# A change to a kernel

A Trainium2 kernel in raw Bass. Each change is traced through the code before it is run; then its result is given, and at the end why.

## The inputs

The reference program's inputs, by name, type and shape:

~~~text
x: float32 [8, 512, 2048]
itok_B_4_50: int32 [8]
itok_B_0_23: int32 [8]
L0_cond_A: float32 [64, 2048, 16]
L0_cond_B: float32 [64, 16, 2048]
L1_cond_W: float32 [2048, 2048]
L1_cond_b: float32 [2048]
L1_cond_lora_As: float32 [32, 2048, 16]
L1_cond_lora_Bs: float32 [32, 16, 2048]
~~~

## The kernel

This version passes the check below.

~~~python
from contextlib import ExitStack
import concourse.bass as bass
from concourse import mybir
F32 = mybir.dt.float32
F32R = mybir.dt.float32r
I32 = mybir.dt.int32
ALU = mybir.AluOpType
ACT = mybir.ActivationFunctionType
P = 128
NB = 8
T = 512
D = 2048
C = D // P
R = 16
SCALE1 = 32.0 / R
DMA = 16
GROUPS = NB // 2
PRODUCTS = 7
H = C // 2
CH = H // 2
PER_GROUP = PRODUCTS * H
STEPS = GROUPS * PER_GROUP
W_BLOCKS = [((0, 0), (1, 1)), ((0, 0), (0, 1)), ((0, 0), None), ((1, 0), (0, 0)),
            ((0, 1), (1, 1)), ((1, 1), None), ((1, 0), (1, 1))]
W_SIGN = [ALU.add, ALU.add, None, ALU.subtract, ALU.subtract, None, ALU.add]
SUMMED = [0, 1, 3, 4, 6]
STAGED = [0, 1, 2, 5, 6]
STREAMED = [1, 2, 5, 6]
RANKED = [3, 4, 5, 6]
W_ONES, W_TWOS, W_PARTS = 3, 2, 2
X_PARTS = 6
BANKS = 4
X_LOAD_AT = (0, 1, 3, 5)
X_SUM_AT = (2, 4, 5, 6)
X_SPLIT_AT = (2, 4, 7, 7)
IMAGE = 32
def where(s):
    g, rest = divmod(s, PER_GROUP)
    return (g, *divmod(rest, H))
def turn(n):
    return 2 * (n // 2) + 1 - n % 2
def background(s):
    if s >= STEPS:
        return []
    g, i, o = where(s)
    if g:
        places = (0, 2, 4, 5)
        return [IMAGE + 16 * g + 4 * i + places.index(o)] if i < 4 and o in places else []
    if 1 <= s <= 16:
        return [2 * s - 2, 2 * s - 1]
    if 19 <= s <= 22:
        return [IMAGE + 2 * (s - 19), IMAGE + 2 * (s - 19) + 1]
    return [IMAGE + 8 + s - 24] if 24 <= s <= 31 else []
def chunk(z):
    return (None, z) if z < IMAGE else (turn((z - IMAGE) // 8), (z - IMAGE) % 8)
def streamed(z):
    n, k = chunk(z)
    return n is None or (k < 4) == (n % 2 == 1)
STEP_OF = {z: s for s in range(STEPS) for z in background(s)}
STREAM = {z: y for y, z in enumerate(z for z in sorted(STEP_OF) if streamed(z))}
CHUNK_OF_STREAM = {y: z for z, y in STREAM.items()}
FIRST = {STEP_OF[IMAGE + 8 * turn(n)]: n for n in range(NB)}
LAST = {STEP_OF[IMAGE + 8 * turn(n) + 7]: n for n in range(NB)}
IMAGE_LAST = {STEP_OF[8 * j + 7]: j for j in range(4)}
RANK_SPLIT = {(2, 7): 3, (4, 0): 4, (5, 0): 5, (6, 0): 6}
def has_sum(s):
    return 0 <= s < STEPS and where(s)[1] in SUMMED
def sums_before(s):
    return sum(has_sum(t) for t in range(s))
def rank_number(g, i):
    return len(RANKED) * g + RANKED.index(i)
def staged_number(p, r):
    g, i = divmod(p, PRODUCTS)
    return CH * (len(STAGED) * g + STAGED.index(i)) + r
def loads_in_slot(p, r):
    g, i = divmod(p, PRODUCTS)
    return 2 * (len(STREAMED) * g + STREAMED.index(i)) + r // 2
def last_staged(p, r):
    q = CH * p + r - 2
    while q // CH % PRODUCTS not in STAGED:
        q -= CH
    return q
def build(nc, x, ids0, ids1, a0, a0_down, b0, w, w_rows, bias, a1, b1, mask, images, out):
    with ExitStack() as ctx:
        def sb(name, shape, dt, stack=ctx):
            return stack.enter_context(nc.sbuf_tensor(name, shape, dt))
        def bank(name):
            return ctx.enter_context(nc.psum_tensor(name, [P, T], F32))
        def sem(name):
            return ctx.enter_context(nc.semaphore(name))
        resident = [sb(f"resident{k}", [P, H, T], F32) for k in range(2)]
        x_stage = [sb(f"x_stage{k}", [P, 2, T], F32) for k in range(2)]
        w_one = [sb(f"w_one{k}", [P, H, P], F32) for k in range(W_ONES)]
        w_two = [sb(f"w_two{k}", [P, H, P], F32) for k in range(W_TWOS)]
        w_hi = [sb(f"w_hi{k}", [P, H, P], F32R) for k in range(W_PARTS)]
        w_lo = [sb(f"w_lo{k}", [P, H, P], F32R) for k in range(W_PARTS)]
        bg_raw = [sb(f"bg_raw{k}", [P, 2, T], F32) for k in range(2)]
        bg_hi = [sb(f"bg_hi{k}", [P, 2, T], F32R) for k in range(2)]
        bg_lo = [sb(f"bg_lo{k}", [P, 2, T], F32R) for k in range(2)]
        down_raw = [sb(f"down_raw{k}", [P, C, R], F32) for k in range(2)]
        down = sb("down", [P, C, 4, 2, R], F32R)
        bias_sb = sb("bias_sb", [P, C], F32)
        ids_sb = sb("ids_sb", [1, 2, NB], I32)
        sums = [sb(f"sums{k}", [P, H, T], F32) for k in range(2)]
        x_hi = [sb(f"x_hi{k}", [P, 2, T], F32R) for k in range(4)]
        x_lo = [sb(f"x_lo{k}", [P, 2, T], F32R) for k in range(4)]
        with ExitStack() as early:
            a0_raw = sb("a0_raw", [P, NB, C, R], F32, early)
            a1_raw = sb("a1_raw", [P, NB, C, R], F32, early)
            sb("first_tiles", [P, 2, T], F32, early)
            a0_hi = sb("a0_hi", [P, C, NB, R], F32R, early)
            a0_lo = sb("a0_lo", [P, C, NB, R], F32R, early)
            a0_rows = sb("a0_rows", [P, D // 2], F32, early)
            b1_rows = sb("b1_rows", [P, D // 2], F32, early)
            image = sb("image", [P, T], F32, early)
            mask_sb = sb("mask_sb", [P, P], F32, early)
            across = sb("across", [P, P], F32, early)
        for k in (4, 5):
            x_hi.append(sb(f"x_hi{k}", [P, 2, T], F32R))
            x_lo.append(sb(f"x_lo{k}", [P, 2, T], F32R))
        sums.append(sb("sums2", [P, H, T], F32))
        rank_raw = sb("rank_raw", [96, D // 2], F32)
        rank_w = sb("rank_w", [96, D // 2], F32R)
        rank_x = [sb(f"rank_x{k}", [96, T], F32R) for k in range(2)]
        rank_sum = sb("rank_sum", [2 * R, T], F32)
        a1_cols = sums[1][:, CH:H, :].rearrange("p o t -> p (o t)")
        acc = [bank(f"acc{k}") for k in range(BANKS)]
        down_ps = bank("down_ps")
        image_ps = [bank(f"image_ps{k}") for k in range(2)]
        ids_loaded = sem("ids_loaded")
        bias_loaded = sem("bias_loaded")
        adapters_loaded = sem("adapters_loaded")
        mask_loaded = sem("mask_loaded")
        rows_loaded = sem("rows_loaded")
        a1_ready = sem("a1_ready")
        across_done = sem("across_done")
        across_ready = sem("across_ready")
        a0_hi_ready = sem("a0_hi_ready")
        a0_ready = sem("a0_ready")
        image_done = sem("image_done")
        image_ready = sem("image_ready")
        image_stored = sem("image_stored")
        w_one_loaded = [sem(f"w_one_loaded{k}") for k in range(W_ONES)]
        w_two_loaded = [sem(f"w_two_loaded{k}") for k in range(W_TWOS)]
        w_summed = sem("w_summed")
        w_hi_ready = sem("w_hi_ready")
        w_ready = sem("w_ready")
        resident_loaded = [[sem(f"resident_loaded{k}_{r}") for r in range(CH)] for k in range(2)]
        x_loaded = [sem(f"x_loaded{k}") for k in range(2)]
        x_summed = sem("x_summed")
        x_hi_ready = sem("x_hi_ready")
        x_ready = sem("x_ready")
        x_used = sem("x_used")
        step_done = sem("step_done")
        first_added = sem("first_added")
        bank_free = sem("bank_free")
        sum_loaded = [sem(f"sum_loaded{o}") for o in range(H)]
        out_stored = [sem(f"out_stored{o}") for o in range(H)]
        bg_loaded = [sem(f"bg_loaded{k}") for k in range(2)]
        bg_hi_ready = sem("bg_hi_ready")
        bg_ready = sem("bg_ready")
        bg_used = sem("bg_used")
        down_loaded = sem("down_loaded")
        down_hi_ready = sem("down_hi_ready")
        down_ready = sem("down_ready")
        down_copied = sem("down_copied")
        down_added = sem("down_added")
        rank_x_hi_ready = sem("rank_x_hi_ready")
        rank_x_ready = sem("rank_x_ready")
        rank_loaded = sem("rank_loaded")
        rank_hi_ready = sem("rank_hi_ready")
        rank_ready = sem("rank_ready")
        rank_done = sem("rank_done")
        block = ctx.enter_context(nc.Block())
        def f32(ap):
            return ap.bitcast(F32)
        def x_chunk(n, k, r):
            return x[n][:, H * k + 2 * r:H * k + 2 * r + 2, :]
        def x_source(p, r):
            i = p % PRODUCTS
            if i in STAGED:
                return x_stage[r % 2][:, :, :]
            return resident[1 if i == 3 else 0][:, 2 * r:2 * r + 2, :]
        def bg_source(z):
            n, k = chunk(z)
            if streamed(z):
                return bg_raw[STREAM[z] % 2][:, :, :]
            return resident[n % 2][:, 2 * (k % 4):2 * (k % 4) + 2, :]
        def rank_side(i):
            return (0 if i in (5, 6) else 1), (1 if i in (4, 5) else 0)
        @block.sync
        def _(sp):
            def load_w(s):
                g, i, o = where(s)
                one, two = W_BLOCKS[i]
                if s >= W_ONES:
                    sp.wait_ge(w_ready, s - W_ONES + 1)
                source = w[H * one[1] + o][:, H * one[0]:H * (one[0] + 1), :]
                sp.dma_start(w_one[s % W_ONES][:, :, :], source).then_inc(w_one_loaded[s % W_ONES], DMA)
                if two:
                    k = sums_before(s)
                    if k >= W_TWOS:
                        sp.wait_ge(w_summed, k - W_TWOS + 1)
                    sp.dma_start(w_two[k % W_TWOS][:, :, :], w[H * two[1] + o][:, H * two[0]:H * (two[0] + 1), :])\
                      .then_inc(w_two_loaded[k % W_TWOS], DMA)
            def load_resident(g, k, r):
                if g:
                    sp.wait_ge(x_summed, staged_number(PRODUCTS * (g - 1) + 5 + k, r) + 1)
                sp.dma_start(resident[k][:, 2 * r:2 * r + 2, :], x_chunk(2 * g + k, k, r))\
                  .then_inc(resident_loaded[k][r], DMA)
            def load_x(p, r):
                g, i = divmod(p, PRODUCTS)
                if i not in STREAMED:
                    return
                sp.wait_ge(x_ready, last_staged(p, r) + 1)
                source = x_chunk(2 * g + 1, 0, r) if i < 3 else x_chunk(2 * g, 1, r)
                sp.dma_start(x_stage[r % 2][:, :, :], source).then_inc(x_loaded[r % 2], DMA)
            def load_bg(z):
                if not streamed(z):
                    return
                y = STREAM[z]
                if y >= 2:
                    sp.wait_ge(bg_ready, CHUNK_OF_STREAM[y - 2] + 1)
                n, k = chunk(z)
                source = w_rows[k // 8][:, 2 * (k % 8):2 * (k % 8) + 2, :] if n is None \
                    else x_chunk(n, 1 - n % 2, k % 4)
                sp.dma_start(bg_raw[y % 2][:, :, :], source).then_inc(bg_loaded[y % 2], DMA)
            def load_sum(s):
                g, i, o = where(s)
                if i == 2:
                    if g:
                        sp.wait_ge(out_stored[o], DMA * (4 * g - 1))
                    elif o >= 2:
                        sp.wait_ge(image_done, 4)
                    sp.dma_start(sums[2][:, o, :], x[2 * g + 1][:, o, :]).then_inc(sum_loaded[o], DMA)
                if i == 4:
                    sp.wait_ge(out_stored[o], DMA * (4 * g + 1))
                    sp.dma_start(sums[2][:, o, :], x[2 * g][:, H + o, :]).then_inc(sum_loaded[o], DMA)
            def store(s):
                g, i, o = where(s)
                if i not in RANKED:
                    return
                side, half = rank_side(i)
                k = rank_number(g, i)
                sp.wait_ge(bank_free, s + 1)
                if k:
                    sp.wait_ge(out_stored[o], DMA * k)
                sp.dma_start(out[C * (2 * g + side) + H * half + o], sums[(2, 1, 2, 0)[i - 3]][:, o, :])\
                  .then_inc(out_stored[o], DMA)
            def adapter(layer, n, table):
                a = sp.value_load(ids_sb[0:1, layer, n:n + 1], min_val=0, max_val=table.shape[0] - 1)
                return table[bass.ds(a, 1)]
            def load_down(n):
                if turn(n):
                    sp.wait_ge(down_ready, turn(n))
                sp.dma_start(down_raw[0][:, :, :], adapter(0, n, b0).rearrange("u p c r -> (u p) c r"))\
                  .then_inc(down_loaded, DMA)
                sp.dma_start(down_raw[1][:, :, :], adapter(1, n, a1).rearrange("u p c r -> (u p) c r"))\
                  .then_inc(down_loaded, DMA)
            def load_rank(g, i):
                side, half = rank_side(i)
                n, cols = 2 * g + side, slice(D // 2 * half, D // 2 * (half + 1))
                if rank_number(g, i):
                    sp.wait_ge(rank_ready, rank_number(g, i))
                sp.wait_ge(image_stored, DMA * 4)
                up = adapter(1, n, b1).rearrange("u r d -> (u r) d")[:, cols]
                for row in range(0, 96, 2 * R):
                    sp.dma_start(rank_raw[row:row + R, :], images[R * n:R * (n + 1), cols]).then_inc(rank_loaded, DMA)
                    sp.dma_start(rank_raw[row + R:row + 2 * R, :], up).then_inc(rank_loaded, DMA)
            def load_rows(half):
                if half:
                    sp.wait_ge(image_ready, 2)
                cols = slice(D // 2 * half, D // 2 * (half + 1))
                for n in range(NB):
                    rows = slice(R * n, R * (n + 1))
                    sp.dma_start(a0_rows[rows, :], adapter(0, n, a0).rearrange("u r d -> (u r) d")[:, cols])\
                      .then_inc(rows_loaded, DMA)
                    sp.dma_start(b1_rows[rows, :], adapter(1, n, b1).rearrange("u r d -> (u r) d")[:, cols])\
                      .then_inc(rows_loaded, DMA)
            sp.dma_start(ids_sb[:, 0, :], ids0).then_inc(ids_loaded, DMA)
            sp.dma_start(ids_sb[:, 1, :], ids1).then_inc(ids_loaded, DMA)
            load_w(0)
            for r in range(CH):
                for k in range(2):
                    load_resident(0, k, r)
            load_w(1)
            sp.wait_ge(ids_loaded, 2 * DMA)
            for n in range(NB):
                sp.dma_start(a0_raw[:, n, :, :], adapter(0, n, a0_down).rearrange("u p c r -> (u p) c r"))\
                  .then_inc(adapters_loaded, DMA)
                sp.dma_start(a1_raw[:, n, :, :], adapter(1, n, a1).rearrange("u p c r -> (u p) c r"))\
                  .then_inc(adapters_loaded, DMA)
            sp.dma_start(mask_sb[:, :], mask).then_inc(mask_loaded, DMA)
            for z in background(1):
                load_bg(z)
            load_w(2)
            load_rows(0)
            sp.dma_start(bias_sb[:, :], bias).then_inc(bias_loaded, DMA)
            for s in range(STEPS):
                g, i, o = where(s)
                p = PRODUCTS * g + i
                if s + W_ONES < STEPS:
                    load_w(s + W_ONES)
                if o in X_LOAD_AT and p + 1 < PRODUCTS * GROUPS:
                    load_x(p + 1, X_LOAD_AT.index(o))
                if g + 1 < GROUPS and i == 5 and o < CH:
                    load_resident(g + 1, 0, o)
                if g + 1 < GROUPS and i == 6 and o < 2:
                    load_resident(g + 1, 1, 2 * o)
                    load_resident(g + 1, 1, 2 * o + 1)
                if s >= 2:
                    store(s - 2)
                for z in background(s + 2):
                    load_bg(z)
                if s + 2 < STEPS:
                    load_sum(s + 2)
                if s - 2 in IMAGE_LAST:
                    j = IMAGE_LAST[s - 2]
                    sp.wait_ge(image_ready, j + 1)
                    sp.dma_start(images[:, T * j:T * (j + 1)], image[:, :]).then_inc(image_stored, DMA)
                    if j == 1:
                        load_rows(1)
                if s + 4 in FIRST:
                    load_down(FIRST[s + 4])
                if i + 1 in RANKED and o == 3:
                    load_rank(g, i + 1)
            for s in (STEPS - 2, STEPS - 1):
                store(s)
            for o in range(H):
                sp.wait_ge(out_stored[o], DMA * 4 * GROUPS)
        @block.tensor
        def _(pe):
            def multiply_chunk(z):
                pe.wait_ge(bg_ready, z + 1)
                n, k = chunk(z)
                hi, lo = bg_hi[z % 2], bg_lo[z % 2]
                if n is None:
                    j, k = divmod(k, 8)
                    ps = image_ps[j % 2]
                    if k == 0 and j >= 2:
                        pe.wait_ge(image_ready, j - 1)
                    if z == 0:
                        pe.wait_ge(a0_ready, 1)
                    for u in range(2):
                        c = 2 * k + u
                        wa = [t[:, c, :, :].rearrange("p n r -> p (n r)") for t in (a0_hi, a0_lo)]
                        pe.matmul(ps[:, :], wa[0], hi[:, u, :], start=(c == 0), stop=False)
                        pe.matmul(ps[:, :], wa[1], hi[:, u, :], start=False, stop=False)
                        mm = pe.matmul(ps[:, :], wa[0], lo[:, u, :], start=False, stop=False)
                    mm.then_inc(bg_used, 1)
                    if k == 7:
                        pe.wait_ge(across_ready, 1)
                        pe.wait_ge(rows_loaded, 2 * NB * DMA * (j // 2 + 1))
                        pe.matmul(ps[:, :], across[:, :], b1_rows[:, T * (j % 2):T * (j % 2 + 1)],
                                  start=False, stop=True).then_inc(image_done, 1)
                    return
                if k == 0:
                    pe.wait_ge(down_ready, turn(n) + 1)
                    if turn(n):
                        pe.wait_ge(down_added, turn(n))
                for u in range(2):
                    c = 2 * k + u
                    weights = down[:, c, :, :, :].rearrange("p h l r -> p (h l r)")
                    pe.matmul(down_ps[:, :], weights, hi[:, u, :], start=(c == 0), stop=False)
                    mm = pe.matmul(down_ps[:, :], weights, lo[:, u, :], start=False, stop=(c == C - 1))
                mm.then_inc(bg_used, 1)
            def add_rank(s):
                g, i, o = where(s)
                if i not in RANKED:
                    return
                side, half = rank_side(i)
                if o == 0:
                    pe.wait_ge(rank_ready, rank_number(g, i) + 1)
                    pe.wait_ge(rank_x_ready, turn(2 * g + side) + 1)
                if i != 6:
                    pe.wait_ge(first_added, 24 * g + 8 * (i - 3) + o + 1)
                pe.matmul(acc[s % BANKS][:, :], rank_w[:, P * o:P * (o + 1)], rank_x[side][:, :],
                          start=False, stop=True, skip_group_check=True).then_inc(rank_done, 1)
            def step(s):
                g, i, o = where(s)
                p = PRODUCTS * g + i
                ps, ws = acc[s % BANKS], s % W_PARTS
                zs = background(s)
                if s >= BANKS:
                    pe.wait_ge(bank_free, s - BANKS + 1)
                pe.wait_ge(w_ready, s + 1)
                for c in range(H):
                    q = CH * p + c // 2
                    if o == 0 and c % 2 == 0:
                        pe.wait_ge(x_ready, q + 1)
                    hi, lo = x_hi[q % X_PARTS][:, c % 2, :], x_lo[q % X_PARTS][:, c % 2, :]
                    pe.matmul(ps[:, :], w_hi[ws][:, c, :], hi, start=(c == 0), stop=False)
                    pe.matmul(ps[:, :], w_hi[ws][:, c, :], lo, start=False, stop=False)
                    mm = pe.matmul(ps[:, :], w_lo[ws][:, c, :], hi, start=False, stop=(c == H - 1))
                    if o == H - 1 and c in (1, 3):
                        mm.then_inc(x_used, 1)
                    if c == H - 1:
                        mm.then_inc(step_done, 1)
                    if c == 1 and len(zs) > 0:
                        multiply_chunk(zs[0])
                    if c == 3 and s >= 1:
                        add_rank(s - 1)
                    if c == 5 and len(zs) > 1:
                        multiply_chunk(zs[1])
            step(0)
            pe.wait_ge(adapters_loaded, 2 * NB * DMA)
            pe.wait_ge(a1_ready, 1)
            for c in range(C):
                mm = pe.matmul(down_ps[:, 0:P], a1_cols[:, P * c:P * (c + 1)], a0_raw[:, :, c, :], start=(c == 0), stop=(c == C - 1))
            mm.then_inc(across_done, 1)
            for s in range(1, STEPS):
                step(s)
            add_rank(STEPS - 1)
        @block.scalar
        def _(act):
            def split_w(s):
                g, i, o = where(s)
                if has_sum(s):
                    act.wait_ge(w_summed, sums_before(s) + 1)
                else:
                    act.wait_ge(w_one_loaded[s % W_ONES], DMA * (s // W_ONES + 1))
                if s >= W_PARTS:
                    act.wait_ge(step_done, s - W_PARTS + 1)
                act.activation(w_hi[s % W_PARTS][:, :, :], w_one[s % W_ONES][:, :, :], ACT.Copy).then_inc(w_hi_ready, 1)
            def split_x(p, r):
                i, q = p % PRODUCTS, CH * p + r
                if i in STAGED:
                    act.wait_ge(x_summed, staged_number(p, r) + 1)
                else:
                    act.wait_ge(resident_loaded[1 if i == 3 else 0][r], DMA * (p // PRODUCTS + 1))
                if q >= X_PARTS:
                    before, part = divmod(q - X_PARTS, CH)
                    if part < 2:
                        act.wait_ge(x_used, 2 * before + part + 1)
                    else:
                        act.wait_ge(step_done, H * (before + 1))
                if q in (4, 5):
                    act.wait_ge(across_done, 1)
                    act.wait_ge(a0_ready, 1)
                act.activation(x_hi[q % X_PARTS][:, :, :], x_source(p, r), ACT.Copy).then_inc(x_hi_ready, 1)
            def split_bg(z):
                n, k = chunk(z)
                if streamed(z):
                    act.wait_ge(bg_loaded[STREAM[z] % 2], DMA * (STREAM[z] // 2 + 1))
                else:
                    act.wait_ge(resident_loaded[n % 2][k % 4], DMA * (n // 2 + 1))
                if z >= 2:
                    act.wait_ge(bg_used, z - 1)
                act.activation(bg_hi[z % 2][:, :, :], bg_source(z), ACT.Copy).then_inc(bg_hi_ready, 1)
            def split_down(n):
                act.wait_ge(down_loaded, 2 * DMA * (turn(n) + 1))
                if turn(n):
                    act.wait_ge(down_added, turn(n))
                act.activation(down[:, :, 0, 0, :], down_raw[0][:, :, :], ACT.Copy)
                act.activation(down[:, :, 0, 1, :], down_raw[1][:, :, :], ACT.Copy, scale=SCALE1).then_inc(down_hi_ready, 1)
            def copy_down(n):
                act.wait_ge(bg_used, IMAGE + 8 * (turn(n) + 1))
                if turn(n) == 0:
                    act.wait_ge(image_stored, 4 * DMA)
                else:
                    act.wait_ge(rank_x_ready, turn(n))
                act.activation(rank_sum[:, :], down_ps[2 * R:4 * R, :], ACT.Copy).then_inc(down_copied, 1)
            def split_rank_x(n):
                act.wait_ge(down_added, turn(n) + 1)
                if n >= 2:
                    act.wait_ge(rank_done, 32 * (n // 2) - (0 if n % 2 == 0 else 16))
                act.activation(rank_x[n % 2][0:2 * R, :], rank_sum[:, :], ACT.Copy)
                act.activation(rank_x[n % 2][2 * R:4 * R, :], rank_sum[:, :], ACT.Copy).then_inc(rank_x_hi_ready, 1)
            def split_rank(g, i):
                m = rank_number(g, i)
                act.wait_ge(rank_loaded, 6 * DMA * (m + 1))
                if m:
                    act.wait_ge(rank_done, H * m)
                act.activation(rank_w[:, :], rank_raw[:, :], ACT.Copy).then_inc(rank_hi_ready, 1)
            split_w(0)
            for r in range(CH):
                split_x(0, r)
            act.wait_ge(adapters_loaded, 2 * NB * DMA)
            act.activation(a1_cols.rearrange("p (c n r) -> p c n r", c=C, n=NB),
                           a1_raw[:, :, :, :].rearrange("p n c r -> p c n r"), ACT.Copy).then_inc(a1_ready, 1)
            act.activation(a0_hi[:, :, :, :], a0_raw[:, :, :, :].rearrange("p n c r -> p c n r"), ACT.Copy)\
               .then_inc(a0_hi_ready, 1)
            for s in range(STEPS):
                g, i, o = where(s)
                p = PRODUCTS * g + i
                if s + 1 < STEPS:
                    split_w(s + 1)
                if o in X_SPLIT_AT[:2] and p + 1 < PRODUCTS * GROUPS:
                    split_x(p + 1, X_SPLIT_AT.index(o))
                if s - 1 in LAST:
                    copy_down(LAST[s - 1])
                for z in background(s + 1):
                    split_bg(z)
                if s - 1 in LAST:
                    split_rank_x(LAST[s - 1])
                if s + 1 in FIRST:
                    split_down(FIRST[s + 1])
                if (i, o) in RANK_SPLIT:
                    split_rank(g, RANK_SPLIT[i, o])
                if o == X_SPLIT_AT[2] and p + 1 < PRODUCTS * GROUPS:
                    split_x(p + 1, 2)
                    split_x(p + 1, 3)
        @block.vector
        def _(dve):
            def sum_w(s):
                if not has_sum(s):
                    return
                k, one = sums_before(s), w_one[s % W_ONES][:, :, :]
                dve.wait_ge(w_one_loaded[s % W_ONES], DMA * (s // W_ONES + 1))
                dve.wait_ge(w_two_loaded[k % W_TWOS], DMA * (k // W_TWOS + 1))
                dve.tensor_tensor(one, one, w_two[k % W_TWOS][:, :, :], W_SIGN[where(s)[1]]).then_inc(w_summed, 1)
            def split_w(s):
                dve.wait_ge(w_hi_ready, s + 1)
                dve.tensor_tensor(w_lo[s % W_PARTS][:, :, :], w_one[s % W_ONES][:, :, :],
                                  f32(w_hi[s % W_PARTS][:, :, :]), ALU.subtract).then_inc(w_ready, 1)
            def sum_x(p, r):
                g, i = divmod(p, PRODUCTS)
                if i not in STAGED:
                    return
                stage, cs = x_stage[r % 2][:, :, :], slice(2 * r, 2 * r + 2)
                if i == 0:
                    for k in range(2):
                        dve.wait_ge(resident_loaded[k][r], DMA * (g + 1))
                    if CH * p + r >= 2:
                        dve.wait_ge(x_ready, last_staged(p, r) + 1)
                    dve.tensor_tensor(stage, resident[0][:, cs, :], resident[1][:, cs, :], ALU.add).then_inc(x_summed, 1)
                    return
                dve.wait_ge(x_loaded[r % 2], DMA * (loads_in_slot(p, r) + 1))
                dve.tensor_tensor(stage, stage, resident[1 if i in (2, 6) else 0][:, cs, :],
                                  ALU.subtract if i in (1, 6) else ALU.add).then_inc(x_summed, 1)
            def split_x(p, r):
                q = CH * p + r
                dve.wait_ge(x_hi_ready, q + 1)
                dve.tensor_tensor(x_lo[q % X_PARTS][:, :, :], x_source(p, r),
                                  f32(x_hi[q % X_PARTS][:, :, :]), ALU.subtract).then_inc(x_ready, 1)
            def split_bg(z):
                dve.wait_ge(bg_hi_ready, z + 1)
                dve.tensor_tensor(bg_lo[z % 2][:, :, :], bg_source(z), f32(bg_hi[z % 2][:, :, :]), ALU.subtract)\
                   .then_inc(bg_ready, 1)
            def add(s):
                g, i, o = where(s)
                ps = acc[s % BANKS][:, :]
                a0, b1, mid = (t[:, o, :] for t in sums)
                if i != 6:
                    dve.wait_ge(step_done, s + 1)
                if i == 0:
                    if g:
                        dve.wait_ge(out_stored[o], DMA * 4 * g)
                    dve.tensor_tensor(a0, ps, resident[0][:, o, :], ALU.add)
                    dve.tensor_tensor(b1, ps, resident[1][:, o, :], ALU.add).then_inc(bank_free, 1)
                if i == 1:
                    dve.tensor_tensor(b1, b1, ps, ALU.add).then_inc(bank_free, 1)
                if i == 2:
                    dve.wait_ge(sum_loaded[o], DMA * (2 * g + 1))
                    dve.tensor_tensor(mid, mid, ps, ALU.add)
                    dve.tensor_tensor(b1, b1, ps, ALU.subtract).then_inc(bank_free, 1)
                if i == 3:
                    dve.tensor_tensor(a0, a0, ps, ALU.add).then_inc(first_added, 1)
                if i == 4:
                    dve.wait_ge(sum_loaded[o], DMA * (2 * g + 2))
                    dve.tensor_tensor(mid, mid, ps, ALU.add).then_inc(first_added, 1)
                if i == 5:
                    dve.tensor_tensor(a0, a0, ps, ALU.subtract).then_inc(first_added, 1)
            def complete(s):
                g, i, o = where(s)
                if i not in RANKED:
                    return
                tile, f = sums[(2, 1, 2, 0)[i - 3]][:, o, :], H * rank_side(i)[1] + o
                dve.wait_ge(rank_done, H * rank_number(g, i) + o + 1)
                dve.scalar_tensor_tensor(out=tile, in0=acc[s % BANKS][:, :], scalar=bias_sb[:, f:f + 1], in1=tile,
                                         op0=ALU.add, op1=ALU.add).then_inc(bank_free, 1)
            def split_down(n):
                dve.wait_ge(down_hi_ready, turn(n) + 1)
                dve.tensor_tensor(down[:, :, 1, 0, :], down_raw[0][:, :, :], f32(down[:, :, 0, 0, :]), ALU.subtract)
                dve.scalar_tensor_tensor(out=down[:, :, 1, 1, :], in0=down_raw[1][:, :, :], scalar=SCALE1,
                                         in1=f32(down[:, :, 0, 1, :]), op0=ALU.mult, op1=ALU.subtract)\
                   .then_inc(down_ready, 1)
            def add_down(n):
                dve.wait_ge(down_copied, turn(n) + 1)
                dve.tensor_tensor(rank_sum[:, :], down_ps[0:2 * R, :], rank_sum[:, :], ALU.add).then_inc(down_added, 1)
            def split_rank_x(n):
                dve.wait_ge(rank_x_hi_ready, turn(n) + 1)
                dve.tensor_tensor(rank_x[n % 2][4 * R:6 * R, :], rank_sum[:, :], f32(rank_x[n % 2][0:2 * R, :]),
                                  ALU.subtract).then_inc(rank_x_ready, 1)
            def split_rank(g, i):
                dve.wait_ge(rank_hi_ready, rank_number(g, i) + 1)
                lo = rank_w[2 * R:4 * R, :]
                dve.tensor_tensor(lo, rank_raw[2 * R:4 * R, :], f32(lo), ALU.subtract).then_inc(rank_ready, 1)
            sum_w(0)
            sum_x(0, 0)
            split_w(0)
            split_x(0, 0)
            for r in range(1, CH):
                sum_x(0, r)
                split_x(0, r)
            sum_w(1)
            dve.memset(f32(down[:, :, 2:4, :, :]), 0.0)
            dve.wait_ge(a0_hi_ready, 1)
            dve.tensor_tensor(a0_lo[:, :, :, :], a0_raw[:, :, :, :].rearrange("p n c r -> p c n r"),
                              f32(a0_hi[:, :, :, :]), ALU.subtract).then_inc(a0_ready, 1)
            dve.wait_ge(bias_loaded, DMA)
            for s in range(STEPS):
                g, i, o = where(s)
                p = PRODUCTS * g + i
                if s >= 1:
                    add(s - 1)
                if s + 1 < STEPS:
                    split_w(s + 1)
                if p + 1 < PRODUCTS * GROUPS:
                    if o in X_SUM_AT:
                        sum_x(p + 1, X_SUM_AT.index(o))
                    if o in X_SPLIT_AT[:2]:
                        split_x(p + 1, X_SPLIT_AT.index(o))
                if s - 1 in LAST:
                    add_down(LAST[s - 1])
                sum_w(s + 2)
                for z in background(s + 1):
                    split_bg(z)
                if s >= 1:
                    complete(s - 1)
                if s == 1:
                    dve.wait_ge(across_done, 1)
                    dve.wait_ge(mask_loaded, DMA)
                    dve.tensor_tensor(across[:, :], down_ps[:, 0:P], mask_sb[:, :], ALU.mult).then_inc(across_ready, 1)
                if s - 1 in IMAGE_LAST:
                    j = IMAGE_LAST[s - 1]
                    dve.wait_ge(image_done, j + 1)
                    dve.wait_ge(rows_loaded, 2 * NB * DMA * (j // 2 + 1))
                    if j:
                        dve.wait_ge(image_stored, DMA * j)
                    dve.tensor_tensor(image[:, :], image_ps[j % 2][:, :], a0_rows[:, T * (j % 2):T * (j % 2 + 1)],
                                      ALU.add).then_inc(image_ready, 1)
                if s - 1 in LAST:
                    split_rank_x(LAST[s - 1])
                if s + 1 in FIRST:
                    split_down(FIRST[s + 1])
                if (i, o) in RANK_SPLIT:
                    split_rank(g, RANK_SPLIT[i, o])
                if o == X_SPLIT_AT[2] and p + 1 < PRODUCTS * GROUPS:
                    split_x(p + 1, 2)
                    split_x(p + 1, 3)
            add(STEPS - 1)
            complete(STEPS - 1)
def kernel(x, itok_B_4_50, itok_B_0_23, L0_cond_A, L0_cond_B, L1_cond_W, L1_cond_b,
           L1_cond_lora_As, L1_cond_lora_Bs):
    import numpy as np
    import concourse.bacc as bacc
    from concourse.bass_utils import run_bass_kernel_spmd
    def laid(a, shape, order):
        return np.ascontiguousarray(np.asarray(a).reshape(shape).transpose(order))
    n0, n1 = L0_cond_A.shape[0], L1_cond_lora_As.shape[0]
    arrays = {
        "x": laid(x, (NB, T, C, P), (0, 3, 2, 1)),
        "ids0": laid(itok_B_4_50, (1, NB), (0, 1)),
        "ids1": laid(itok_B_0_23, (1, NB), (0, 1)),
        "a0": laid(L0_cond_A, (n0, D, R), (0, 2, 1)),
        "a0_down": laid(L0_cond_A, (n0, C, P, R), (0, 2, 1, 3)),
        "b0": laid(L0_cond_B, (n0, R, C, P), (0, 3, 2, 1)),
        "w": laid(L1_cond_W, (C, P, C, P), (0, 3, 2, 1)),
        "w_rows": laid(L1_cond_W, (D // T, T, C, P), (0, 3, 2, 1)),
        "bias": laid(L1_cond_b, (C, P), (1, 0)),
        "a1": laid(L1_cond_lora_As, (n1, C, P, R), (0, 2, 1, 3)),
        "b1": laid(L1_cond_lora_Bs, (n1, R, D), (0, 1, 2)),
        "mask": np.kron(np.eye(NB), np.full((R, R), SCALE1)).astype(np.float32),
    }
    nc = bacc.Bacc("TRN2", target_bir_lowering=False, num_devices=1, dynamic_dma_scratch_size=1024)
    aps = [nc.dram_tensor(name, a.shape, mybir.dt.from_np(a.dtype), kind="ExternalInput").ap()
           for name, a in arrays.items()]
    images = nc.dram_tensor("images", (P, D), F32, kind="Internal").ap()
    out = nc.dram_tensor("out", (NB * C, P, T), F32, kind="ExternalOutput").ap()
    build(nc, *aps, images, out)
    got = run_bass_kernel_spmd(nc, [arrays], core_ids=[0]).results[0]["out"]
    return np.ascontiguousarray(got.reshape(NB, C, P, T).transpose(0, 3, 1, 2)).reshape(NB, T, D)
~~~

## The check

Each version is built for the chip and then run in the instruction-level simulator with its race detector on. The run must end, and the outputs must be finite and agree with the reference within bounds. A version can fail by a data race, a semaphore race, a deadlock, NaN or inf, wrong values, a read of memory that it has not written, or a refusal by the build. The simulator fills memory that was never written with NaN and refuses most reads of bytes that still belong to an earlier tile.

## Change 1, to the kernel above

~~~diff
--- before.py
+++ after.py
@@ -64,9 +64,11 @@
 IMAGE_LAST = {STEP_OF[8 * j + 7]: j for j in range(4)}
 RANK_SPLIT = {(2, 7): 3, (4, 0): 4, (5, 0): 5, (6, 0): 6}
 def has_sum(s):
-    return 0 <= s < STEPS and where(s)[1] in SUMMED
+    return 0 <= s < PER_GROUP and where(s)[1] in SUMMED
 def sums_before(s):
     return sum(has_sum(t) for t in range(s))
+def kept_in_slot(s):
+    return sum(has_sum(t) for t in range(s % W_ONES, s + 1, W_ONES))
 def rank_number(g, i):
     return len(RANKED) * g + RANKED.index(i)
 def staged_number(p, r):
@@ -80,7 +82,7 @@
     while q // CH % PRODUCTS not in STAGED:
         q -= CH
     return q
-def build(nc, x, ids0, ids1, a0, a0_down, b0, w, w_rows, bias, a1, b1, mask, images, out):
+def build(nc, x, ids0, ids1, a0, a0_down, b0, w, w_rows, bias, a1, b1, mask, w_sums, images, out):
     with ExitStack() as ctx:
         def sb(name, shape, dt, stack=ctx):
             return stack.enter_context(nc.sbuf_tensor(name, shape, dt))
@@ -99,8 +101,6 @@
         bg_lo = [sb(f"bg_lo{k}", [P, 2, T], F32R) for k in range(2)]
         down_raw = [sb(f"down_raw{k}", [P, C, R], F32) for k in range(2)]
         down = sb("down", [P, C, 4, 2, R], F32R)
-        bias_sb = sb("bias_sb", [P, C], F32)
-        ids_sb = sb("ids_sb", [1, 2, NB], I32)
         sums = [sb(f"sums{k}", [P, H, T], F32) for k in range(2)]
         x_hi = [sb(f"x_hi{k}", [P, 2, T], F32R) for k in range(4)]
         x_lo = [sb(f"x_lo{k}", [P, 2, T], F32R) for k in range(4)]
@@ -123,6 +123,8 @@
         rank_w = sb("rank_w", [96, D // 2], F32R)
         rank_x = [sb(f"rank_x{k}", [96, T], F32R) for k in range(2)]
         rank_sum = sb("rank_sum", [2 * R, T], F32)
+        bias_sb = sb("bias_sb", [P, C], F32)
+        ids_sb = sb("ids_sb", [1, 2, NB], I32)
         a1_cols = sums[1][:, CH:H, :].rearrange("p o t -> p (o t)")
         acc = [bank(f"acc{k}") for k in range(BANKS)]
         down_ps = bank("down_ps")
@@ -143,6 +145,7 @@
         w_one_loaded = [sem(f"w_one_loaded{k}") for k in range(W_ONES)]
         w_two_loaded = [sem(f"w_two_loaded{k}") for k in range(W_TWOS)]
         w_summed = sem("w_summed")
+        w_kept = [sem(f"w_kept{k}") for k in range(W_ONES)]
         w_hi_ready = sem("w_hi_ready")
         w_ready = sem("w_ready")
         resident_loaded = [[sem(f"resident_loaded{k}_{r}") for r in range(CH)] for k in range(2)]
@@ -195,14 +198,26 @@
                 one, two = W_BLOCKS[i]
                 if s >= W_ONES:
                     sp.wait_ge(w_ready, s - W_ONES + 1)
-                source = w[H * one[1] + o][:, H * one[0]:H * (one[0] + 1), :]
+                    if has_sum(s - W_ONES):
+                        sp.wait_ge(w_kept[s % W_ONES], DMA * kept_in_slot(s - W_ONES))
+                if g and two:
+                    made = s % PER_GROUP
+                    sp.wait_ge(w_kept[made % W_ONES], DMA * kept_in_slot(made))
+                    source = w_sums[SUMMED.index(i), o]
+                else:
+                    source = w[H * one[1] + o][:, H * one[0]:H * (one[0] + 1), :]
                 sp.dma_start(w_one[s % W_ONES][:, :, :], source).then_inc(w_one_loaded[s % W_ONES], DMA)
-                if two:
+                if two and not g:
                     k = sums_before(s)
                     if k >= W_TWOS:
                         sp.wait_ge(w_summed, k - W_TWOS + 1)
                     sp.dma_start(w_two[k % W_TWOS][:, :, :], w[H * two[1] + o][:, H * two[0]:H * (two[0] + 1), :])\
                       .then_inc(w_two_loaded[k % W_TWOS], DMA)
+            def keep_sum(s):
+                if has_sum(s):
+                    sp.wait_ge(w_summed, sums_before(s) + 1)
+                    sp.dma_start(w_sums[SUMMED.index(where(s)[1]), where(s)[2]], w_one[s % W_ONES][:, :, :])\
+                      .then_inc(w_kept[s % W_ONES], DMA)
             def load_resident(g, k, r):
                 if g:
                     sp.wait_ge(x_summed, staged_number(PRODUCTS * (g - 1) + 5 + k, r) + 1)
@@ -296,9 +311,11 @@
             load_w(2)
             load_rows(0)
             sp.dma_start(bias_sb[:, :], bias).then_inc(bias_loaded, DMA)
+            keep_sum(0)
             for s in range(STEPS):
                 g, i, o = where(s)
                 p = PRODUCTS * g + i
+                keep_sum(s + 1)
                 if s + W_ONES < STEPS:
                     load_w(s + W_ONES)
                 if o in X_LOAD_AT and p + 1 < PRODUCTS * GROUPS:
@@ -666,8 +683,9 @@
     nc = bacc.Bacc("TRN2", target_bir_lowering=False, num_devices=1, dynamic_dma_scratch_size=1024)
     aps = [nc.dram_tensor(name, a.shape, mybir.dt.from_np(a.dtype), kind="ExternalInput").ap()
            for name, a in arrays.items()]
+    w_sums = nc.dram_tensor("w_sums", (len(SUMMED), H, P, H, P), F32, kind="Internal").ap()
     images = nc.dram_tensor("images", (P, D), F32, kind="Internal").ap()
     out = nc.dram_tensor("out", (NB * C, P, T), F32, kind="ExternalOutput").ap()
-    build(nc, *aps, images, out)
+    build(nc, *aps, w_sums, images, out)
     got = run_bass_kernel_spmd(nc, [arrays], core_ids=[0]).results[0]["out"]
     return np.ascontiguousarray(got.reshape(NB, C, P, T).transpose(0, 3, 1, 2)).reshape(NB, T, D)
~~~

### Trace

1. Hunks in order.
- `has_sum` is limited to `s < PER_GROUP`; `kept_in_slot` is new.
- `build` takes a DRAM tensor `w_sums`.
- `bias_sb` and `ids_sb` leave the place before `sums` and are now allocated after `rank_sum`.
- Three semaphores `w_kept` are added.
- `load_w` gains waits on `w_kept`, and from group 1 on reads `w_sums`; the `w_two` load happens only in group 0.
- `keep_sum` stores a summed `w_one` slot to `w_sums`. It is called with 0 before the loop and with `s + 1` at the top of each trip.
- The host declares `w_sums` as (5, 8, P, 8, P) and passes it.

2. `has_sum` and the engines. For s = 56, `has_sum` is False, so DVE `sum_w(56)` returns and ACT `split_w(56)` waits `w_one_loaded[2] >= 16 * 19`. Slot 2 gets one load for each of s = 2, 5, ..., 56, which is 19 loads. The count agrees. `sums_before` is now used only for group 0 sums, so `w_summed` ends at 5 * 8 = 40 and nobody waits for more.

3. Store and reload of sums. `keep_sum(0)` waits `w_summed >= 1`, and the DVE instruction that increments it is the in-place `tensor_tensor(one, one, ...)`, so the finished sum is stored. `load_w(3)` waits `w_ready >= 1` and `w_kept[0] >= 16 * kept_in_slot(0) = 16`, so slot 0 is not overwritten under the store. Middle trip: s = 27 has i = 3, o = 3; `load_w(30)` waits `w_kept[0]` for the sums among 0, 3, ..., 27. Each store of a slot is awaited before that slot is loaded again, so two stores never share one semaphore in flight. Last: s = 55 is in slot 1, and `load_w(58)` waits for it. Reload: s = 56 has `made = 0` and waits `w_kept[0] >= 16`, a value long reached. The shape `w_sums[k, o]` is [P, H, P], equal to the slot. The Trainium skill's DMA page says that the full completion count means that the data has landed, so the DRAM read is ordered after its write.

4. Could `keep_sum(s + 1)` stall SP in a cycle? It needs DVE `sum_w(s + 1)`, which sits in DVE trip s - 1 (or the prologue for 0 and 1). That trip needs `w_one_loaded` for s + 1, issued by SP in trip s - 2, and the `x_loaded` of its `sum_x`: at o = 6 this is the load issued at o = 5, an earlier SP trip. Its `add(s - 2)` needs PE step s - 2, whose `w_ready` comes from DVE trip s - 3. Its background chunks were loaded in earlier SP trips. In the prologue, `bias_loaded` and `adapters_loaded` are issued before `keep_sum(0)`. No edge returns to SP trip s, so no cycle is found.

5. The moved tiles. Whose bytes do `bias_sb` and `ids_sb` take now? The `early` stack closes before `x_hi4`, so later tiles are laid over it. Byte offsets per partition from the start of `early`:
- `a0_raw` 0 to 8192, `a1_raw` to 16384, `first_tiles` to 20480, `a0_hi` to 28672, `a0_lo` to 36864, `a0_rows` to 40960, `b1_rows` to 45056, `image` to 47104, `mask_sb` to 47616, `across` to 48128.
- Afterwards: `x_hi4`, `x_lo4`, `x_hi5`, `x_lo5` to 16384, `sums2` to 32768, `rank_raw` to 36864, `rank_w` to 40960, the two `rank_x` to 45056, `rank_sum` to 47104.
This overlay fits the waits in the code: q in (4, 5) waits `across_done` and `a0_ready`, and `copy_down` waits `image_stored` before writing `rank_sum`.
The next tiles are `bias_sb`, 16 * 4 = 64 bytes, at 47104 to 47168, and `ids_sb`, 2 * 8 * 4 = 64 bytes, at 47168 to 47232. Both lie inside `mask_sb`.

6. Are the accesses to those bytes kept apart? In SP order: the ids DMAs write `ids_sb`; `sp.wait_ge(ids_loaded, 2 * DMA)`; the `value_load`s for `a0_down` and `a1`; then `sp.dma_start(mask_sb[:, :], mask).then_inc(mask_loaded, DMA)`; then `load_bg`, `load_w(2)`, `load_rows(0)`; then `sp.dma_start(bias_sb[:, :], bias)`.
`load_rows(0)` calls `adapter`, whose `value_load` reads `ids_sb[0:1, layer, n:n + 1]`. Between it and the mask DMA no SP line waits on `mask_loaded`; the only such wait is on DVE at s = 1. The mask DMA writes partition 0, bytes 47104 to 47616, over the ids. That read and that write have no order.

7. The second pair. The mask DMA and the bias DMA both write 47104 to 47168 of all partitions. Nothing between their issues waits on `mask_loaded`. The skill's DMA page states that two DMAs through one engine are not ordered in their writes and that only the completion semaphore orders them. DVE reads `mask_sb` at s = 1 after both `bias_loaded` and `mask_loaded`, but that does not order the two writes.

8. What the values would become. Mask row 0 holds 2.0 in columns 0 to 15 and zero in 16 to 31, the words under `ids_sb`. Once the mask lands, every later id reads 0, and bias and mask corrupt each other in their 64 common bytes. Wrong values would follow, but only at the output, after the unordered accesses. The bytes under `ids_sb` are written before their first read, and no unwritten memory is read there.

9. Space: 128 bytes leave the part below `early`, and the later stack reaches 47232, below the 48128 peak, so the build does not run out of room.

10. Weighing: the `w_sums` path closes in steps 2 to 4. The move of `ids_sb` and `bias_sb` puts them on live `mask_sb` bytes, with an unordered mask write against the `load_rows(0)` id reads, and against the bias write. This holds on every schedule and comes in the prologue, ahead of any value comparison. The forecast is a data race.

Verdict before the run: it fails with a data race (chance of passing: 4 in 100).

### Result

The version read memory that it had not written, or went out of bounds.

~~~text
RuntimeError: Attempt to read data for sbuf tensor ids_sb (id: 59) accessed memory that's potentially conflicting with
  - mask_sb (line 88, 
~~~

## Trying a fix

Steps 5 and 6 found it: the message's `ids_sb` read and `mask_sb` meet in `ids_sb`'s bytes 47168 to 47232. Line 88 is the `return` in `sb`; the message is cut after it. Both moved tiles need bytes outside the `early` overlay, which also cures step 7's pair.

~~~diff
--- before.py
+++ after.py
@@ -102,4 +102,6 @@
         down_raw = [sb(f"down_raw{k}", [P, C, R], F32) for k in range(2)]
         down = sb("down", [P, C, 4, 2, R], F32R)
+        bias_sb = sb("bias_sb", [P, C], F32)
+        ids_sb = sb("ids_sb", [1, 2, NB], I32)
         sums = [sb(f"sums{k}", [P, H, T], F32) for k in range(2)]
         x_hi = [sb(f"x_hi{k}", [P, 2, T], F32R) for k in range(4)]
@@ -124,6 +126,4 @@
         rank_x = [sb(f"rank_x{k}", [96, T], F32R) for k in range(2)]
         rank_sum = sb("rank_sum", [2 * R, T], F32)
-        bias_sb = sb("bias_sb", [P, C], F32)
-        ids_sb = sb("ids_sb", [1, 2, NB], I32)
         a1_cols = sums[1][:, CH:H, :].rearrange("p o t -> p (o t)")
         acc = [bank(f"acc{k}") for k in range(BANKS)]
~~~

Allocated before `sums`, both tiles keep bytes of their own for the whole kernel, and the layout and its peak are those of the passing version. The remaining risk is the `w_sums` path, which the early stop hid: groups 1 to 3 lose their `w_summed` waits. `w_ready` still guards each `w_one` slot, `w_kept` guards each store, and the other tiles have their own waits, so a pass is likely. Chance of passing: 92 in 100.

The patched version passed the check.

The run confirms that the layout with both tiles before `sums` passes, and with it the `w_sums` path; the patched version was not run on a chip. The patch cures the fault by giving the ids and the bias bytes of their own, and adds no wait. It takes back the move of the two tiles and keeps the stored sums. The bias part was not tested alone; the code shows no further place to mend.

## Why change 1 failed

The deciding rule comes from the check's text: most reads of bytes that still belong to an earlier tile are refused. Here the mask DMA gives `mask_sb` the bytes of the ids, and nothing writes the ids again before they are read. The reading instruction is likely a `value_load` of `load_rows(0)`, issued after the mask DMA. Before the change both tiles stood ahead of `sums`, outside the space that `early` releases.

A run on a chip would give wrong values too (inferred, not run): mask row 0 has zeros in columns 16 to 31, the words under the ids, so reads after the mask has landed would select adapter 0.

The trace in hindsight. Steps 5 and 6 reach the right pair of tiles and the right bytes. Step 8 stops short at "no unwritten memory is read there": the ids are indeed written before they are read, but this tests only half of the read rule, which also covers bytes of another tile. Step 10 then ranked the missing order first, assuming without a check that the race detector would speak before the read check; its forecast of a data race was wrong. A wait on `mask_loaded` before `load_rows(0)` would have ordered the accesses and still left the ids overwritten, which shows that ownership, not order, is the root.

The second fault, in step 7, is real in the code, though this message does not report it. The patched version lacks it, since `bias_sb` no longer overlaps `mask_sb`. Steps 2 to 4 and 9 stand.

To carry over. When a change moves a long-lived tile behind a closed allocation stack, add up its byte range against the tiles of that stack, and look for any read of it after one of those tiles is written over its bytes and before the long-lived tile is written again; such a read is of another tile's data, whether or not a wait orders it.
